# A change to a kernel

A Trainium2 kernel in Tile for eight cores. Each change is traced through the code before it is run; then its result is given, and at the end why.

## The inputs

From the reference program:

~~~python
kernel_name = 'mk_cond_resid_d2_seqx_r2_b13ec0'
~~~

The reference program's inputs, by name, type and shape, before any split over the cores:

~~~text
x: bfloat16 [8, 1024, 512]
cond_512: bfloat16 [8, 256]
L0_cond_weight: bfloat16 [512, 512]
L0_cond_bias: bfloat16 [512]
L0_cond_affine_w: bfloat16 [512, 256]
L0_cond_affine_b: bfloat16 [512]
L1_cond_k_aff_w: bfloat16 [512, 256]
L1_cond_k_aff_b: bfloat16 [512]
L1_cond_k_w: bfloat16 [512, 512]
L1_cond_k_b: bfloat16 [512]
L1_cond_o_aff_w: bfloat16 [512, 256]
L1_cond_o_aff_b: bfloat16 [512]
L1_cond_o_w: bfloat16 [512, 512]
L1_cond_o_b: bfloat16 [512]
~~~

## The kernel

This version passes the check below.

~~~python
import math
from contextlib import ExitStack
from concourse import mybir
from concourse.libnrt import PhysicalAddress, get_dma_mask_from_physical, logical_to_physical_core_id
from concourse.masks import make_identity
F32 = mybir.dt.float32
BF16 = mybir.dt.bfloat16
ACT = mybir.ActivationFunctionType
ALU = mybir.AluOpType
AX = mybir.AxisListType.X
P = 128
B, L, C, H, D = 8, 1024, 512, 16, 32
CT = C // P
CH = 256
NCH = L // CH
NS = 2
CS = CH // 4
NG = 16
ALL = ("core_a", "core_b", "hbm")
SCALE = 1.0 / math.sqrt(D)
BIG = 30000.0
def input_shard_spec():
    return {"x": (ALL, None, None), "cond_512": (ALL, None)}
def kernel(tc, ins, outs):
    nc = tc.nc
    out = outs[0]
    x, cond = ins["x"], ins["cond_512"]
    Ws = [ins["L0_cond_weight"], ins["L1_cond_k_w"], ins["L1_cond_o_w"]]
    As = [ins["L0_cond_affine_w"], ins["L1_cond_k_aff_w"], ins["L1_cond_o_aff_w"]]
    vecs = [ins["L0_cond_affine_b"], ins["L0_cond_bias"], ins["L1_cond_k_aff_b"], ins["L1_cond_k_b"],
            ins["L1_cond_o_aff_b"], ins["L1_cond_o_b"]]
    with ExitStack() as st:
        const = st.enter_context(tc.tile_pool(name="const", bufs=1))
        work = st.enter_context(tc.tile_pool(name="work", bufs=2))
        rcv = st.enter_context(tc.tile_pool(name="rcv", bufs=1))
        psT = st.enter_context(tc.psum_pool(name="psT", bufs=2))
        psX = st.enter_context(tc.psum_pool(name="psX", bufs=3))
        pieces = [(n, 0, P) for n in range(NCH - 1)] + [(NCH - 1, 0, 64), (NCH - 1, 64, P)]
        oall = [const.tile([P, 2, C], BF16, name=f"oall{n}") for n in range(NCH)]
        with tc.manual_schedule():
            body(tc, nc, const, work, psT, psX, oall, x, cond, Ws, As, vecs)
        ev = [rcv.tile([P, B, 2, C], BF16, name=f"ev{n}") for n in range(NCH)]
        pid = nc.sync.partition_id()
        with tc.collective(replica_groups=[list(range(8))], shared_outs=[e[:] for e in ev], sems=2 * len(pieces)) as cc:
            for arm in tc.SwitchCoreId([mybir.EngineType.Pool]):
                rank = arm.logical % 8
                first = arm.logical - rank
                phys = [logical_to_physical_core_id(first + r, arm.node_id_4, trn_type="TRN2") for r in range(8)]
                pa = PhysicalAddress.from_phys(phys[0])
                masks = [get_dma_mask_from_physical(ps, phys[0]) for ps in phys]
                total = [sum(bin(m).count("1") for m in masks[4 * f:4 * f + 4]) for f in range(2)]
                for i, (n, p0, p1) in enumerate(pieces):
                    cc.remote_dma(ev[n][p0:p1, rank], oall[n][p0:p1], remote_sem=cc.sems[2 * i + rank // 4], pid=pa.pnc,
                                  routing_id=pa.rid, dma_engine_mask=masks[rank])
                if rank == 0:
                    for i, (n, p0, p1) in enumerate(pieces):
                        for f in range(2):
                            cc.wait_inc(cc.sems[2 * i + f], total[f], acquire=[ev[n][p0:p1, 4 * f:4 * f + 4]])
            with tc.If(pid == 0):
                for n, p0, p1 in pieces:
                    dst = out[:, CH * n:CH * n + CH, :].rearrange("b (p e) o -> p b (e o)", e=2)
                    for hb in range(2):
                        bs = slice(4 * hb, 4 * hb + 4)
                        nc.sync.dma_start(out=dst[p0:p1, bs], in_=ev[n][p0:p1, bs].rearrange("p b e o -> p b (e o)"))
def body(tc, nc, const, work, psT, psX, oall, x, cond, Ws, As, vecs):
    def tile(shape, dt, name):
        return const.tile(shape, dt, name=name)
    aff = [const.tile([P, CT, 256], BF16, name="aff", bufs=3) for i in range(3)]
    Wn = [const.tile([P, CT, C], BF16, name="Wn", bufs=3) for i in range(3)]
    xs = tile([P, NCH, 2, C], BF16, "xs")
    wbc = tile([P, 256], BF16, "wbc")
    vrow = [tile([8, P], BF16, "vrow0"), tile([12, P], BF16, "vrow1")]
    obr = tile([1, C], BF16, "obr")
    ident = tile([P, P], BF16, "ident")
    ones = tile([P, C], BF16, "ones")
    def ldw(eng, i):
        eng.dma_start(out=Wn[i][:], in_=Ws[i].rearrange("(t p) s -> p t s", p=P))
    def lda(eng, i):
        eng.dma_start(out=aff[i][:], in_=As[i].rearrange("(t p) s -> p t s", p=P))
    def ldv(eng, i):
        r = 4 * (i if i < 2 else i - 2)
        eng.dma_start(out=vrow[i >= 2][r:r + 4, :], in_=vecs[i].rearrange("(t p) -> t p", p=P))
    def ldx(eng, n):
        eng.dma_start(out=xs[:, n], in_=x[0, CH * n:CH * n + CH, :].rearrange("(e p) c -> p e c", p=P))
    warmed = tile([P, CT], F32, "warmed")
    mhalf = tile([P, CT], F32, "mhalf")
    nc.gpsimd.memset(mhalf[:], -0.5)
    nc.vector.memset(ones[:], 1.0)
    make_identity(nc, ident[:])
    wv = Ws[0].rearrange("(t p) s -> p t s", p=P)
    lda(nc.scalar, 0)
    nc.scalar.dma_start(out=Wn[0][:, :, 0:256], in_=wv[:, :, 0:256])
    nc.scalar.activation(warmed[:], mhalf[:], ACT.Exp)
    nc.sync.dma_start(out=wbc[:], in_=cond[0:1, :].to_broadcast([P, 256]))
    ldv(nc.sync, 0)
    ldv(nc.sync, 1)
    nc.sync.dma_start(out=Wn[0][:, :, 256:512], in_=wv[:, :, 256:512])
    ldx(nc.sync, 0)
    lda(nc.sync, 1)
    ldw(nc.sync, 1)
    for i in range(2, 5):
        ldv(nc.sync, i)
    nc.sync.dma_start(out=obr[:], in_=vecs[5].rearrange("(a s) -> a s", a=1))
    ldx(nc.sync, 1)
    lda(nc.sync, 2)
    ldw(nc.sync, 2)
    ldx(nc.sync, 2)
    ldx(nc.sync, 3)
    i16 = tile([P, 16], BF16, "i16")
    blk = tile([P, 8], BF16, "blk")
    mP = tile([P, 4], F32, "mP")
    mB = tile([P, 4], F32, "mB")
    mL = tile([P, 4], F32, "mL")
    B16 = tile([P, P], BF16, "B16")
    E32 = tile([P, D], BF16, "E32")
    vcol = tile([P, 20], F32, "vcol")
    style = tile([P, 3, CT], F32, "style")
    s2 = tile([P, 3, CT], BF16, "s2")
    demod = tile([P, 3, CT], F32, "demod")
    WT = [tile([P, CT, C], BF16, f"WT{i}") for i in range(3)]
    WS = tile([P, CT, C], BF16, "WS")
    Zp = [tile([P, CS, 48], BF16, f"Zp{i}") for i in range(2)]
    x1T = [tile([P, CT, CH], BF16, f"x1T{n}") for n in range(NCH)]
    gains = [1.0 / 16.0, 1.0, 1.0]
    vofs = [0, 8, 16]
    def style_sums(i, t0=0, t1=CT):
        for t in range(t0, t1):
            junk = work.tile([P, 256], BF16, name="junk")
            nc.vector.tensor_tensor_reduce(
                out=junk[:], in0=aff[i][:, t, :], in1=wbc[:], op0=ALU.mult, op1=ALU.add,
                scale=gains[i], scalar=0.0, accum_out=style[:, i, t:t + 1])
    def style_end(i):
        nc.vector.tensor_add(style[:, i, :], style[:, i, :], vcol[:, vofs[i]:vofs[i] + CT])
    def transposes(i, pts):
        for ct in range(CT):
            for ot in range(CT):
                nc.tensor.transpose(pts[ct // 2][:, ct % 2, ot * P:(ot + 1) * P], Wn[i][:, ot, ct * P:(ct + 1) * P],
                                    ident[:])
    def tbanks():
        return [psX.tile([P, 2, C], BF16, name="pX") for _ in range(2)]
    def styled(i, pts):
        for ct, pt in ((0, pts[0]), (2, pts[1]), (1, pts[0]), (3, pts[1])):
            if ct < 2:
                nc.vector.tensor_scalar(out=WT[i][:, ct, :], in0=pt[:, ct % 2, :], scalar1=style[:, i, ct:ct + 1],
                                        scalar2=None, op0=ALU.mult)
            else:
                nc.scalar.activation(WT[i][:, ct, :], pt[:, ct % 2, :], ACT.Copy, scale=style[:, i, ct:ct + 1])
    def squares_s(i, on_act):
        sq = work.tile([P, CT, C], BF16, name="sq")
        nc.vector.tensor_mul(sq[:, 0:2, :], WT[i][:, 0:2, :], WT[i][:, 0:2, :])
        if on_act:
            nc.scalar.activation(sq[:, 2:4, :], WT[i][:, 2:4, :], ACT.Square)
        else:
            nc.vector.tensor_mul(sq[:, 2:4, :], WT[i][:, 2:4, :], WT[i][:, 2:4, :])
        return sq
    def demods(i, sq, rhs):
        pd = psT.tile([P, CT], F32, name="pT")
        for ot in range(CT):
            for ct in range(CT):
                nc.tensor.matmul(pd[:, ot:ot + 1], lhsT=sq[:, ct, ot * P:(ot + 1) * P], rhs=rhs(ct),
                                 start=ct == 0, stop=ct == CT - 1)
        tmp = work.tile([P, CT], F32, name="tmp")
        nc.vector.tensor_scalar(out=tmp[:], in0=pd[:], scalar1=1e-8, scalar2=None, op0=ALU.add)
        nc.gpsimd.tensor_tensor(out=demod[:, i, :], in0=tmp[:], in1=mhalf[:], op=ALU.pow)
    def scaled(i):
        dg = work.tile([P, CT, P], BF16, name="dg", bufs=1)
        for ot in range(CT):
            nc.vector.tensor_scalar(out=dg[:, ot, :], in0=ident[:], scalar1=demod[:, i, ot:ot + 1], scalar2=None,
                                    op0=ALU.mult)
        for ct in range(CT):
            pt = psT.tile([P, 512], F32, name="pT")
            for ot in range(CT):
                nc.tensor.matmul(pt[:, ot * P:(ot + 1) * P], lhsT=Wn[i][:, ot, ct * P:(ct + 1) * P],
                                 rhs=dg[:, ot, :], start=True, stop=True, skip_group_check=True)
            if ct % 2:
                nc.vector.tensor_scalar(out=WT[i][:, ct, :], in0=pt[:], scalar1=style[:, i, ct:ct + 1],
                                        scalar2=None, op0=ALU.mult)
            else:
                nc.scalar.activation(WT[i][:, ct, :], pt[:], ACT.Copy, scale=style[:, i, ct:ct + 1])
    def xpose(n, on_dve=0, xT=None):
        xT = xT or work.tile([P, CT, CH], BF16, name="xT", bufs=3)
        for e in range(2):
            pt = psT.tile([P, CT, P], BF16, name="pT")
            for ct in range(CT):
                nc.tensor.transpose(pt[:, ct, :], xs[:, n, e, ct * P:(ct + 1) * P], ident[:])
            if e < on_dve:
                nc.vector.tensor_copy(out=xT[:, :, e * P:(e + 1) * P], in_=pt[:])
            else:
                nc.scalar.copy(out=xT[:, :, e * P:(e + 1) * P], in_=pt[:])
        return xT
    def evac(out, ps, i, ot, on_dve):
        b = 4 + 8 * i
        if on_dve:
            nc.vector.tensor_scalar(out=out, in0=ps, scalar1=demod[:, i, ot:ot + 1], scalar2=vcol[:, b + ot:b + ot + 1],
                                    op0=ALU.mult, op1=ALU.add)
        else:
            nc.scalar.activation(out, ps, ACT.Identity, bias=vcol[:, b + ot:b + ot + 1], scale=demod[:, i, ot:ot + 1])
    def l0_mm(n, xT, o2, ps=None):
        ps = ps or psT.tile([P, 2, CH], F32, name="pT")
        for k in range(2):
            ot = 2 * o2 + k
            for ct in range(CT):
                nc.tensor.matmul(ps[:, k, :], lhsT=WT[0][:, ct, ot * P:(ot + 1) * P], rhs=xT[:, ct, :],
                                 start=ct == 0, stop=ct == CT - 1)
        return ps
    def l0_evac(ps, o2, dve=()):
        y = work.tile([P, 2, CH], BF16, name="y", bufs=3)
        for k in range(2):
            evac(y[:, k, :], ps[:, k, :], 0, 2 * o2 + k, k in dve)
        return y
    def l0_end(n, xT, o2, y):
        nc.vector.tensor_scalar(out=y[:], in0=y[:], scalar1=-256.0, scalar2=256.0, op0=ALU.max, op1=ALU.min)
        nc.vector.tensor_add(x1T[n][:, 2 * o2:2 * o2 + 2, :], y[:], xT[:, 2 * o2:2 * o2 + 2, :])
    kTs, Lt = {}, {}
    def kproj_mm(n, o2, ps=None):
        if o2 == 0:
            kTs[n] = work.tile([P, CT, CH], BF16, name="kT")
        ps = ps or psT.tile([P, 2, CH], F32, name="pT")
        for k in range(2):
            ot = 2 * o2 + k
            for ct in range(CT):
                nc.tensor.matmul(ps[:, k, :], lhsT=WT[1][:, ct, ot * P:(ot + 1) * P], rhs=x1T[n][:, ct, :],
                                 start=ct == 0, stop=ct == CT - 1)
        return ps
    def kproj_evac(n, o2, ps, on_dve=False):
        for k in range(2):
            ot = 2 * o2 + k
            evac(kTs[n][:, ot, :], ps[:, k, :], 1, ot, on_dve)
    def select(n, s):
        kv = kTs[n][:].rearrange("p i (s c w) -> p i s c w", s=2, c=4)
        ps = psT.tile([P, 4, CT, 32], F32, name="pT")
        for r in range(4):
            for c in range(4):
                nc.tensor.matmul(ps[32 * c:32 * c + 32, r], lhsT=ident[:, 32 * r:32 * r + 32],
                                 rhs=kv[:, :, s, c, :], start=True, stop=True, skip_group_check=True)
        nc.scalar.copy(out=Zp[n % 2][:, 32 * s:32 * s + 32, 0:16].rearrange("p t (i r) -> p r i t", r=4), in_=ps[:])
    def expand(n, s, pool=1):
        Lt[n, s] = work.tile([P, 32, 4, 16], BF16, name="L", bufs=3)
        for c in range(4):
            eng = nc.gpsimd if c < pool else nc.vector
            eng.tensor_scalar(out=Lt[n, s][:, :, c, :], in0=Zp[n % 2][:, 32 * s:32 * s + 32, 0:16],
                                    scalar1=mL[:, c:c + 1], scalar2=None, op0=ALU.mult)
    def scores(n, s):
        px = psX.tile([P, 2, 512], F32, name="pX")
        for g in range(NG):
            for e in range(2):
                t = 32 * s + 2 * g + e
                nc.tensor.matmul(px[64 * e:64 * e + 64, g // 8, 48 * (g % 8):48 * (g % 8) + 48],
                                 lhsT=Lt[n, s][:, 2 * g + e].rearrange("p c j -> p (c j)"), rhs=Zp[n % 2][:, t, :],
                                 start=g % 8 == 0, stop=False, skip_group_check=True)
        return px, px[:, :, 0:384].rearrange("p k (g w) -> p k g w", w=48)
    def maxes(n, s, px, sv):
        nm = work.tile([P, 2, 8], BF16, name="nm", bufs=3)
        nc.vector.tensor_reduce(out=nm[:], in_=sv[:, :, :, 0:16], axis=AX, op=ALU.max, negate=True)
        dm = work.tile([P, NG, 16], BF16, name="dm", bufs=3)
        nc.vector.tensor_tensor(out=dm[:], in0=i16[:].unsqueeze(1).to_broadcast([P, NG, 16]),
                                in1=nm[:].rearrange("p k g -> p (k g)").unsqueeze(2).to_broadcast([P, NG, 16]),
                                op=ALU.mult)
        Vn = V[(NS * n + s) % 3]
        nc.scalar.copy(out=Vn[:, :, 0:32].rearrange("p (k g) d -> p k g d", k=2), in_=sv[:, :, :, 16:48])
        return dm, Vn
    V = [tile([P, NG, 33], BF16, f"V{i}") for i in range(3)]
    def exps(px, sv, dm, Vn):
        for k in range(2):
            nc.tensor.matmul(sv[:, k, :, 0:16], lhsT=B16[:], rhs=dm[:, 8 * k:8 * k + 8, :], start=False, stop=True,
                             skip_group_check=True)
        pbd = work.tile([P, NG, 2, 4, 8], BF16, name="pbd", bufs=3)
        for c in range(4):
            nc.scalar.activation(pbd[:, :, :, c, :].rearrange("p (k g) e i -> p k g i e", k=2),
                                 sv[:, :, :, 0:16].rearrange("p k g (i e) -> p k g i e", e=2), ACT.Exp,
                                 bias=mB[:, c:c + 1], scale=SCALE)
        return px, pbd, Vn
    aTs = {}
    def attn(n, s, px, pbd, Vn):
        if s == 0:
            aTs[n] = work.tile([P, 8, P], BF16, name="aT")
        for g in range(NG):
            for e in range(2):
                es = slice(64 * e, 64 * e + 64)
                nc.tensor.matmul(px[es, g // 8, 33 * (g % 8):33 * (g % 8) + 33],
                                 lhsT=pbd[es, g].rearrange("p e c i -> p (e c i)"), rhs=Vn[es, g, :],
                                 start=True, stop=True, skip_group_check=True)
    def norm(n, s, px):
        av = px[:, :, 0:264].rearrange("p k (g d) -> p k g d", d=33)
        rd = work.tile([P, 2, 8], F32, name="rd")
        nc.vector.reciprocal(rd[:], av[:, :, :, 32])
        an = work.tile([P, 2, 8, D], BF16, name="an")
        nc.vector.tensor_tensor(out=an[:], in0=av[:, :, :, 0:32], in1=rd[:].unsqueeze(3).to_broadcast([P, 2, 8, D]),
                                op=ALU.mult)
        nc.vector.transpose(out=aTs[n][:].rearrange("p i (s c u) -> p s u c i", s=2, c=4)[:, s],
                            in_=an[:].rearrange("p k g d -> p (k g d)"))
    pos = {}
    def resid(n, p0=0, p1=P, po=None):
        if po is None:
            px = psX.tile([P, 2, C], F32, name="pX")
            po = [px[:, 0], px[:, 1]]
        pos[n] = po
        xv = x1T[n][:].rearrange("p f (w g) -> p f g w", g=2)
        for g in range(2):
            nc.tensor.matmul(po[g][p0:p1, :], lhsT=ones[0:1, p0:p1], rhs=obr[:], start=True, stop=False,
                             skip_group_check=True)
            for ft in range(CT):
                nc.tensor.matmul(po[g][p0:p1, ft * P:(ft + 1) * P], lhsT=xv[:, ft, g, p0:p1], rhs=ident[:],
                                 start=False, stop=False, skip_group_check=True)
    def oproj(n, i0, i1, p0=0, p1=P):
        po = pos[n]
        for i in range(i0, i1):
            for g in range(2):
                gs = slice(64 * g, 64 * g + 64)
                w = WT[2] if i % 2 == g else WS
                nc.tensor.matmul(po[g][p0:p1, :], lhsT=aTs[n][gs, i, p0:p1], rhs=w[gs, i // 2, :],
                                 start=False, stop=i == 7, skip_group_check=True)
    def oend(n, p0=0, p1=P):
        po = pos[n]
        nc.scalar.copy(out=oall[n][p0:p1, 0], in_=po[0][p0:p1, :])
        nc.vector.tensor_copy(out=oall[n][p0:p1, 1], in_=po[1][p0:p1, :])
    def one_bank(pool, nm):
        return pool.tile([P, 512], F32, name=nm)
    def half(ps):
        return ps[:].rearrange("p (k t) -> p k t", k=2)
    def spin(ps, k):
        for _ in range(k):
            nc.tensor.matmul(ps, lhsT=ones[:, 0:P], rhs=ones[:], start=True, stop=True, skip_group_check=True)
    with nc.allow_low_precision("sums of one 1 and zeros"):
        nc.vector.tensor_reduce(out=i16[:], in_=ident[:].rearrange("p (a q) -> p q a", q=16), axis=AX, op=ALU.add)
        nc.vector.tensor_reduce(out=blk[:], in_=ident[:].rearrange("p (a q) -> p a q", q=16), axis=AX, op=ALU.add)
        nc.vector.tensor_reduce(out=E32[:], in_=ident[:].rearrange("p (a q) -> p q a", q=D), axis=AX, op=ALU.add)
    nc.vector.tensor_reduce(out=mP[:], in_=blk[:].rearrange("p (a t) -> p t a", t=4), axis=AX, op=ALU.add)
    nc.vector.tensor_scalar(out=mB[:], in0=mP[:], scalar1=BIG, scalar2=-BIG, op0=ALU.mult, op1=ALU.add)
    nc.vector.tensor_reduce(out=mL[:], in_=blk[:].rearrange("p (a t) -> p a t", t=2), axis=AX, op=ALU.add)
    nc.vector.tensor_copy(out=B16[:].rearrange("p (a q) -> p a q", q=16), in_=blk[:].unsqueeze(2).to_broadcast([P, 8, 16]))
    for i in range(3):
        nc.gpsimd.memset(V[i][:, :, 32:33], 1.0)
    def zpack(n):
        nc.gpsimd.tensor_copy(out=Zp[n][:, :, 16:48], in_=E32[:].unsqueeze(1).to_broadcast([P, CS, D]))
    zpack(0)
    spin(one_bank(psT, "pT")[:], 9)
    pv = psT.tile([P, 8], BF16, name="pT")
    nc.tensor.transpose(pv[:], vrow[0][:], ident[0:8, 0:8])
    style_sums(0)
    nc.vector.tensor_copy(out=vcol[:, 0:8], in_=pv[:])
    style_end(0)
    pt = tbanks()
    transposes(0, pt)
    styled(0, pt)
    xT = {0: xpose(0)}
    pb = half(one_bank(psX, "pX"))
    spin(pb.rearrange("p k t -> p (k t)"), 6)
    sq0 = squares_s(0, False)
    style_sums(1, 0, 2)
    pa = l0_mm(0, xT[0], 0)
    demods(0, sq0, lambda ct: ones[:, 0:1])
    style_sums(1, 2, 4)
    pw = psT.tile([P, 12], BF16, name="pT")
    nc.tensor.transpose(pw[:], vrow[1][:], ident[0:12, 0:12])
    nc.vector.tensor_copy(out=vcol[:, 8:20], in_=pw[:])
    style_end(1)
    pt = tbanks()
    transposes(1, pt)
    ya = l0_evac(pa, 0)
    l0_mm(0, xT[0], 1, pb)
    xT[1] = work.tile([P, CT, CH], BF16, name="xT", bufs=3)
    styled(1, pt)
    yb = l0_evac(pb, 1, (0, 1))
    l0_end(0, xT[0], 0, ya)
    l0_end(0, xT[0], 1, yb)
    sq1 = squares_s(1, True)
    xpose(1, 0, xT[1])
    pa, pb = half(one_bank(psX, "pX")), half(one_bank(psX, "pX"))
    spin(pb.rearrange("p k t -> p (k t)"), 4)
    kproj_mm(0, 0, pa)
    demods(1, sq1, lambda ct: ones[:, 0:1])
    kproj_mm(0, 1, pb)
    zpack(1)
    kproj_evac(0, 0, pa)
    kproj_evac(0, 1, pb, True)
    pa, pb = half(one_bank(psX, "pX")), half(one_bank(psX, "pX"))
    l0_mm(1, xT[1], 0, pa)
    select(0, 0)
    expand(0, 0, 0)
    l0_mm(1, xT[1], 1, pb)
    ya = l0_evac(pa, 0)
    select(0, 1)
    yb = l0_evac(pb, 1, (0, 1))
    l0_end(1, xT[1], 0, ya)
    l0_end(1, xT[1], 1, yb)
    style_sums(2)
    style_end(2)
    nc.vector.tensor_mul(s2[:, 2, :], style[:, 2, :], style[:, 2, :])
    sq2 = work.tile([P, CT, C], BF16, name="sq")
    wt2 = tile([P, 2, C], BF16, "wt2")
    pt2 = []
    def sq2_part():
        for ct in range(2):
            nc.scalar.activation(sq2[:, ct, :], pt2[0][:, ct, :], ACT.Square)
        nc.vector.tensor_copy(out=wt2[:], in_=pt2[0][:, 2:4, :])
        nc.gpsimd.tensor_mul(sq2[:, 2:4, :], wt2[:], wt2[:])
    def period(h, prev):
        n, s = divmod(h, 2)
        nxt, nxt2 = n + 1 < NCH, n + 2 < NCH
        px, sv = scores(n, s)
        dm, Vn = maxes(n, s, px, sv)
        if prev:
            attn(*divmod(h - 1, 2), *prev)
        if s == 0:
            if nxt:
                kproj_evac(n + 1, 0, kproj_mm(n + 1, 0))
        elif nxt:
            select(n + 1, 0)
        nxtprev = exps(px, sv, dm, Vn)
        if prev:
            norm(*divmod(h - 1, 2), prev[0])
        if s == 0:
            expand(n, 1, n < 2)
            if nxt:
                kproj_evac(n + 1, 1, kproj_mm(n + 1, 1))
            if n == 0:
                xT[2] = xpose(2, 2)
                pt2.append(psX.tile([P, CT, C], BF16, name="pX"))
                transposes(2, [pt2[0][:, 0:2], pt2[0][:, 2:4]])
                sq2_part()
            elif n == 1:
                scaled(2)
                for g in range(2):
                    gs, gt = slice(64 * g, 64 * g + 64), slice(64 - 64 * g, 128 - 64 * g)
                    nc.sync.dma_start(out=WS[gs], in_=WT[2][gt])
            else:
                resid(n - 1)
                oproj(n - 1, 0, 8 if n == 3 else 4)
                if n == 3:
                    oend(n - 1)
            if n + 3 < NCH:
                xT[n + 3] = xpose(n + 3, 2)
        else:
            if nxt:
                expand(n + 1, 0, n < 1)
            if nxt2:
                ya = l0_evac(l0_mm(n + 2, xT[n + 2], 0), 0)
            if n == 0:
                demods(2, sq2, lambda ct: s2[:, 2, ct:ct + 1])
            elif n == 1:
                resid(0)
                oproj(0, 0, 4)
            elif n == 2:
                oproj(1, 4, 8)
                oend(1)
            if nxt2:
                yb = l0_evac(l0_mm(n + 2, xT[n + 2], 1), 1, (1,))
                l0_end(n + 2, xT[n + 2], 0, ya)
                l0_end(n + 2, xT[n + 2], 1, yb)
            if n == 1:
                oproj(0, 4, 8)
                oend(0)
            if nxt:
                select(n + 1, 1)
        return nxtprev
    prev = None
    for h in range(2 * NCH):
        prev = period(h, prev)
    n = NCH - 1
    resid(n, 0, 64, [one_bank(psT, "pT"), one_bank(psT, "pT")])
    oproj(n, 0, 8, 0, 64)
    attn(n, 1, *prev)
    norm(n, 1, prev[0])
    oend(n, 0, 64)
    resid(n, 64, P, [one_bank(psX, "pX"), one_bank(psX, "pX")])
    oproj(n, 0, 8, 64, P)
    oend(n, 64, P)
~~~

## The check

Each version is built for the chip and then run in the instruction-level simulator with its race detector on. The run must end, and the outputs must be finite and agree with the reference within bounds. A version can fail by a data race, a semaphore race, a deadlock, NaN or inf, wrong values, a read of memory that it has not written, or a refusal by the build. The simulator fills memory that was never written with NaN and refuses most reads of bytes that still belong to an earlier tile. Tile gives a tile its slot at its first write; tiles of one tag take their slots in the order in which the code first writes them, while other ready work may be reordered; a deadlock over slots is found when the kernel is built. The race detector takes semaphore waits and drains, with what follows from them, as order. Queue order serves between TensorE's matmuls and transposes, except in the row-tile case below; on another engine it does not order a compute instruction's write after an earlier compute instruction's read, whatever the distance. It also counts as data races, when nothing orders them, two engines on one PSUM bank and 32-partition quadrant, reads included; two matmuls from different row tiles of one tiling mode into one bank and quadrant; and two Pool instructions in which different Q7 cores both read or both write the same 16 partitions, the cores being counted from each operand's start partition. A wait on an engine's compute instruction covers its earlier compute instructions. Most reads of SBUF or PSUM bytes last written under another tensor's name are refused, padding included.

## Change 1, to the kernel above

~~~diff
--- before.py
+++ after.py
@@ -33,8 +33,8 @@
         const = st.enter_context(tc.tile_pool(name="const", bufs=1))
         work = st.enter_context(tc.tile_pool(name="work", bufs=2))
         rcv = st.enter_context(tc.tile_pool(name="rcv", bufs=1))
-        psT = st.enter_context(tc.psum_pool(name="psT", bufs=2))
-        psX = st.enter_context(tc.psum_pool(name="psX", bufs=3))
+        psT = st.enter_context(tc.psum_pool(name="psT", bufs=4))
+        psX = st.enter_context(tc.psum_pool(name="psX", bufs=2))
         pieces = [(n, 0, P) for n in range(NCH - 1)] + [(NCH - 1, 0, 64), (NCH - 1, 64, P)]
         oall = [const.tile([P, 2, C], BF16, name=f"oall{n}") for n in range(NCH)]
         with tc.manual_schedule():
@@ -70,7 +70,7 @@
     xs = tile([P, NCH, 2, C], BF16, "xs")
     wbc = tile([P, 256], BF16, "wbc")
     vrow = [tile([8, P], BF16, "vrow0"), tile([12, P], BF16, "vrow1")]
-    obr = tile([1, C], BF16, "obr")
+    obr = tile([P, C], BF16, "obr")
     ident = tile([P, P], BF16, "ident")
     ones = tile([P, C], BF16, "ones")
     def ldw(eng, i):
@@ -100,12 +100,12 @@
     ldw(nc.sync, 1)
     for i in range(2, 5):
         ldv(nc.sync, i)
-    nc.sync.dma_start(out=obr[:], in_=vecs[5].rearrange("(a s) -> a s", a=1))
     ldx(nc.sync, 1)
     lda(nc.sync, 2)
     ldw(nc.sync, 2)
     ldx(nc.sync, 2)
     ldx(nc.sync, 3)
+    nc.sync.dma_start(out=obr[:], in_=vecs[5].rearrange("(a s) -> a s", a=1).to_broadcast([P, C]))
     i16 = tile([P, 16], BF16, "i16")
     blk = tile([P, 8], BF16, "blk")
     mP = tile([P, 4], F32, "mP")
@@ -137,7 +137,7 @@
                 nc.tensor.transpose(pts[ct // 2][:, ct % 2, ot * P:(ot + 1) * P], Wn[i][:, ot, ct * P:(ct + 1) * P],
                                     ident[:])
     def tbanks():
-        return [psX.tile([P, 2, C], BF16, name="pX") for _ in range(2)]
+        return [psT.tile([P, 2, C], BF16, name="pT") for _ in range(2)]
     def styled(i, pts):
         for ct, pt in ((0, pts[0]), (2, pts[1]), (1, pts[0]), (3, pts[1])):
             if ct < 2:
@@ -234,12 +234,13 @@
                 nc.tensor.matmul(ps[32 * c:32 * c + 32, r], lhsT=ident[:, 32 * r:32 * r + 32],
                                  rhs=kv[:, :, s, c, :], start=True, stop=True, skip_group_check=True)
         nc.scalar.copy(out=Zp[n % 2][:, 32 * s:32 * s + 32, 0:16].rearrange("p t (i r) -> p r i t", r=4), in_=ps[:])
-    def expand(n, s, pool=1):
-        Lt[n, s] = work.tile([P, 32, 4, 16], BF16, name="L", bufs=3)
+    Lb = [tile([P, 32, 4, 16], BF16, f"L{i}") for i in range(3)]
+    def expand(n, s, on_pool):
+        Lt[n, s] = lt = Lb[(2 * n + s) % 3]
         for c in range(4):
-            eng = nc.gpsimd if c < pool else nc.vector
-            eng.tensor_scalar(out=Lt[n, s][:, :, c, :], in0=Zp[n % 2][:, 32 * s:32 * s + 32, 0:16],
-                                    scalar1=mL[:, c:c + 1], scalar2=None, op0=ALU.mult)
+            eng = nc.gpsimd if c in on_pool else nc.vector
+            qs = slice(32 * c, 32 * c + 32)
+            eng.tensor_copy(out=lt[qs, :, c, :], in_=Zp[n % 2][qs, 32 * s:32 * s + 32, 0:16])
     def scores(n, s):
         px = psX.tile([P, 2, 512], F32, name="pX")
         for g in range(NG):
@@ -290,18 +291,16 @@
         nc.vector.transpose(out=aTs[n][:].rearrange("p i (s c u) -> p s u c i", s=2, c=4)[:, s],
                             in_=an[:].rearrange("p k g d -> p (k g d)"))
     pos = {}
-    def resid(n, p0=0, p1=P, po=None):
-        if po is None:
-            px = psX.tile([P, 2, C], F32, name="pX")
-            po = [px[:, 0], px[:, 1]]
-        pos[n] = po
+    def resid(n, p0=0, p1=P, po=None, bias=False):
+        pos[n] = po = po or [one_bank(psT, "pT"), one_bank(psT, "pT")]
         xv = x1T[n][:].rearrange("p f (w g) -> p f g w", g=2)
         for g in range(2):
-            nc.tensor.matmul(po[g][p0:p1, :], lhsT=ones[0:1, p0:p1], rhs=obr[:], start=True, stop=False,
-                             skip_group_check=True)
+            if bias:
+                nc.tensor.matmul(po[g][p0:p1, :], lhsT=ones[0:1, p0:p1], rhs=obr[0:1, :], start=True, stop=False,
+                                 skip_group_check=True)
             for ft in range(CT):
                 nc.tensor.matmul(po[g][p0:p1, ft * P:(ft + 1) * P], lhsT=xv[:, ft, g, p0:p1], rhs=ident[:],
-                                 start=False, stop=False, skip_group_check=True)
+                                 start=ft == 0 and not bias, stop=False, skip_group_check=True)
     def oproj(n, i0, i1, p0=0, p1=P):
         po = pos[n]
         for i in range(i0, i1):
@@ -310,6 +309,9 @@
                 w = WT[2] if i % 2 == g else WS
                 nc.tensor.matmul(po[g][p0:p1, :], lhsT=aTs[n][gs, i, p0:p1], rhs=w[gs, i // 2, :],
                                  start=False, stop=i == 7, skip_group_check=True)
+    def oend_bias(n):
+        for g in range(2):
+            nc.vector.tensor_add(oall[n][:, g], pos[n][g][:], obr[:])
     def oend(n, p0=0, p1=P):
         po = pos[n]
         nc.scalar.copy(out=oall[n][p0:p1, 0], in_=po[0][p0:p1, :])
@@ -334,6 +336,8 @@
     def zpack(n):
         nc.gpsimd.tensor_copy(out=Zp[n][:, :, 16:48], in_=E32[:].unsqueeze(1).to_broadcast([P, CS, D]))
     zpack(0)
+    for lt in Lb:
+        nc.gpsimd.memset(lt[:], 0.0)
     spin(one_bank(psT, "pT")[:], 9)
     pv = psT.tile([P, 8], BF16, name="pT")
     nc.tensor.transpose(pv[:], vrow[0][:], ident[0:8, 0:8])
@@ -366,34 +370,29 @@
     l0_end(0, xT[0], 1, yb)
     sq1 = squares_s(1, True)
     xpose(1, 0, xT[1])
-    pa, pb = half(one_bank(psX, "pX")), half(one_bank(psX, "pX"))
+    pa, pb = half(one_bank(psT, "pT")), half(one_bank(psX, "pX"))
     spin(pb.rearrange("p k t -> p (k t)"), 4)
     kproj_mm(0, 0, pa)
     demods(1, sq1, lambda ct: ones[:, 0:1])
     kproj_mm(0, 1, pb)
-    zpack(1)
     kproj_evac(0, 0, pa)
     kproj_evac(0, 1, pb, True)
-    pa, pb = half(one_bank(psX, "pX")), half(one_bank(psX, "pX"))
+    pa, pb = half(one_bank(psT, "pT")), half(one_bank(psT, "pT"))
     l0_mm(1, xT[1], 0, pa)
     select(0, 0)
-    expand(0, 0, 0)
+    expand(0, 0, (3,))
     l0_mm(1, xT[1], 1, pb)
     ya = l0_evac(pa, 0)
+    yb = l0_evac(pb, 1)
     select(0, 1)
-    yb = l0_evac(pb, 1, (0, 1))
     l0_end(1, xT[1], 0, ya)
-    l0_end(1, xT[1], 1, yb)
-    style_sums(2)
-    style_end(2)
-    nc.vector.tensor_mul(s2[:, 2, :], style[:, 2, :], style[:, 2, :])
     sq2 = work.tile([P, CT, C], BF16, name="sq")
     wt2 = tile([P, 2, C], BF16, "wt2")
-    pt2 = []
-    def sq2_part():
-        for ct in range(2):
-            nc.scalar.activation(sq2[:, ct, :], pt2[0][:, ct, :], ACT.Square)
-        nc.vector.tensor_copy(out=wt2[:], in_=pt2[0][:, 2:4, :])
+    def square2():
+        pts = tbanks()
+        transposes(2, pts)
+        nc.scalar.activation(sq2[:, 0:2, :], pts[0][:], ACT.Square)
+        nc.vector.tensor_copy(out=wt2[:], in_=pts[1][:])
         nc.gpsimd.tensor_mul(sq2[:, 2:4, :], wt2[:], wt2[:])
     def period(h, prev):
         n, s = divmod(h, 2)
@@ -402,23 +401,25 @@
         dm, Vn = maxes(n, s, px, sv)
         if prev:
             attn(*divmod(h - 1, 2), *prev)
+        if h == 0:
+            l0_end(1, xT[1], 1, yb)
         if s == 0:
+            if prev:
+                norm(*divmod(h - 1, 2), prev[0])
             if nxt:
-                kproj_evac(n + 1, 0, kproj_mm(n + 1, 0))
-        elif nxt:
-            select(n + 1, 0)
-        nxtprev = exps(px, sv, dm, Vn)
-        if prev:
-            norm(*divmod(h - 1, 2), prev[0])
-        if s == 0:
-            expand(n, 1, n < 2)
-            if nxt:
-                kproj_evac(n + 1, 1, kproj_mm(n + 1, 1))
+                k0 = kproj_mm(n + 1, 0)
+                k1 = kproj_mm(n + 1, 1)
+                kproj_evac(n + 1, 0, k0)
+                kproj_evac(n + 1, 1, k1)
+            out = exps(px, sv, dm, Vn)
+            expand(n, 1, (0, 1, 2, 3) if n < 2 else ())
+            if nxt2:
+                xT[n + 2] = xpose(n + 2, 2)
             if n == 0:
-                xT[2] = xpose(2, 2)
-                pt2.append(psX.tile([P, CT, C], BF16, name="pX"))
-                transposes(2, [pt2[0][:, 0:2], pt2[0][:, 2:4]])
-                sq2_part()
+                square2()
+                style_sums(2)
+                style_end(2)
+                nc.vector.tensor_mul(s2[:, 2, :], style[:, 2, :], style[:, 2, :])
             elif n == 1:
                 scaled(2)
                 for g in range(2):
@@ -428,41 +429,43 @@
                 resid(n - 1)
                 oproj(n - 1, 0, 8 if n == 3 else 4)
                 if n == 3:
-                    oend(n - 1)
-            if n + 3 < NCH:
-                xT[n + 3] = xpose(n + 3, 2)
+                    oend_bias(n - 1)
         else:
             if nxt:
-                expand(n + 1, 0, n < 1)
-            if nxt2:
-                ya = l0_evac(l0_mm(n + 2, xT[n + 2], 0), 0)
+                select(n + 1, 0)
+            if n == 2:
+                oproj(1, 4, 8)
+            out = exps(px, sv, dm, Vn)
             if n == 0:
                 demods(2, sq2, lambda ct: s2[:, 2, ct:ct + 1])
-            elif n == 1:
-                resid(0)
-                oproj(0, 0, 4)
-            elif n == 2:
-                oproj(1, 4, 8)
-                oend(1)
+            if nxt:
+                expand(n + 1, 0, (0, 1, 2, 3) if n < 2 else ())
+            norm(*divmod(h - 1, 2), prev[0])
+            if n == 2:
+                oend_bias(1)
             if nxt2:
-                yb = l0_evac(l0_mm(n + 2, xT[n + 2], 1), 1, (1,))
+                pa = l0_mm(n + 2, xT[n + 2], 0)
+                pb = l0_mm(n + 2, xT[n + 2], 1)
+                ya = l0_evac(pa, 0)
+                yb2 = l0_evac(pb, 1, (1,))
                 l0_end(n + 2, xT[n + 2], 0, ya)
-                l0_end(n + 2, xT[n + 2], 1, yb)
-            if n == 1:
-                oproj(0, 4, 8)
-                oend(0)
+                l0_end(n + 2, xT[n + 2], 1, yb2)
             if nxt:
                 select(n + 1, 1)
-        return nxtprev
+            if n == 1:
+                resid(0)
+                oproj(0, 0, 8)
+                oend_bias(0)
+        return out
     prev = None
     for h in range(2 * NCH):
         prev = period(h, prev)
     n = NCH - 1
-    resid(n, 0, 64, [one_bank(psT, "pT"), one_bank(psT, "pT")])
+    resid(n, 0, 64, bias=True)
     oproj(n, 0, 8, 0, 64)
     attn(n, 1, *prev)
     norm(n, 1, prev[0])
     oend(n, 0, 64)
-    resid(n, 64, P, [one_bank(psX, "pX"), one_bank(psX, "pX")])
+    resid(n, 64, P, bias=True)
     oproj(n, 0, 8, 64, P)
     oend(n, 64, P)
~~~

### Trace

1. The hunks in order.
 - Pools: psT goes from 2 to 4 buffers and psX from 3 to 2.
 - `obr` becomes [P, C]. Its load is a broadcast, moved behind the x loads on sync.
 - `tbanks` takes two pT tiles instead of two pX tiles.
 - `expand` writes fixed tiles `Lb[0..2]` with partition-quadrant copies; the `mL` masks go.
 - `resid` takes pT banks and makes the bias matmul optional. `oend_bias` adds `obr` on VectorE.
 - Three Pool memsets clear `Lb`, placed after `zpack(0)`.
 - Preamble: some banks move to psT, `zpack(1)` is deleted, style 2 work moves, `square2` replaces `sq2_part`.
 - `period` is reordered, and in the tail the two `resid` calls take `bias=True` in place of their bank lists.

2. PSUM space. pT tiles are at most 2 KiB: [P, 2, C] BF16 is 2·512·2 = 2048 bytes. A pX tile [P, 2, 512] F32 is 4096 bytes, two banks. The sum is 4·1 + 2·2 = 8 banks, which is exactly all of PSUM. It fits. In SBUF the three L tiles keep their 4096 bytes each, and `obr` keeps its 1 KiB per partition.

3. Can pT run out in the preamble? At `transposes(1, pt)` the live tiles are `pa`, still waiting for `l0_evac(pa, 0)`, and the two transpose banks. `pd` has been read into `tmp` and `pw` into `vcol`. That is three of four slots, given a free pool; the former code also held `pa` in two slots across `pd` and `pw`, so allocation from the free slots is what it used. Closed.

4. Can pT run out in the periods? At h=4, `resid(1)` keeps two banks through h=5, while `select(3, 0)` takes one more; `oend_bias(1)` then frees the two before `select(3, 1)`. At h=3, `pa`, `pb` and `select(2, 1)` are all read out by earlier lines before `resid(0)`. The tail has two banks for partitions 0–63 and two for 64–127, four in all. No cycle is visible.

5. psX with two buffers: `scores` at h holds one tile while the tile of h−1 lives until `norm(h-1)`. That norm stands inside period h in both branches, ahead of the scores of h+1. The preamble's two `pb` tiles are read out before h=0's scores or have earlier readers. Closed.

6. `resid` without bias: for each g the first matmul has `start=ft == 0 and not bias`, writing columns 0–127. By the Trainium skill's PSUM page, this clears the bits of the whole bank over the written quadrants, so ft = 1..3 overwrite their own columns and `oproj` accumulates. The bias comes from `obr` on all 128 partitions in `oend_bias`. In the tail, `obr[0:1, :]` is partition 0 of the same broadcast. The values agree.

7. `expand` values: `blk[p, a]` marks p // 16 = a, and `mL` sums pairs, so `mL[p, c]` is 1 only for p // 32 = c. Copying partitions 32c to 32c+31 into column block c of a zeroed tile gives the same data. The slot index (2n+s) % 3 runs 0, 1, 2, 0, 1, 2, 0, 1, and every reuse rewrites the same quadrants, so the zeros elsewhere stay.

8. Pool cores: memset of `lt` puts cores 6 and 7 on partitions 96–127, while the copy with c = 3 starts at partition 96 and counts from core 0. Is the pair ordered? The later `demod` pow on Pool follows the memsets; ACT's evacuation waits for it, then `select` and its ACT copy into `Zp[0]`, and the Pool copy waits for that copy. A wait on the pow covers the memsets, so for `expand(0, 0, (3,))` it is ordered. The four copies of `expand(0, 1, ...)` touch disjoint quadrants. Against `sq2`'s multiply the bytes differ; whether partitions alone would count is not settled by the printed lines as a certain race.

9. Names in `period`: `yb` is only read there (the local is `yb2`), so the closure finds the preamble's value at h=0. `l0_end(1, xT[1], 1, yb)` precedes `kproj_mm(1, 0)`, which reads `x1T[1]`. `out` is a local name. `xT[2]` is made at h=0 and used at h=1, `xT[3]` at h=2 and h=3. `style[:, 2]`, `s2` and `sq2` are written at h=0 before `demods(2, ...)` at h=1. Sound.

10. The removed line: who now writes `Zp[1][:, :, 16:48]`? `Zp` has two tiles of [P, CS, 48] with CS = 64. The writers are `select`, whose ACT copy goes to `Zp[n % 2][:, 32 * s:32 * s + 32, 0:16]`, and `zpack(n)`, which writes `Zp[n][:, :, 16:48]`. After the change only `zpack(0)` is called; the added lines contain no other `zpack` and no other write into `Zp`. For tile 1, columns 16–47 of all 64 t entries have no writer.

11. Are they read? At h=0 and h=1, n=0, and only `Zp[0]` is used by `scores`. At h=1, `select(1, 0)` and `select(1, 1)` fill `Zp[1]` columns 0–15, and `expand(1, 0)` reads only those. At h=2, `scores(1, 0)` has `rhs=Zp[n % 2][:, t, :]` with n % 2 = 1 and t = 0..31: all 48 columns, including 16–47. `Zp1` is a const tile under its own name, and no earlier tile provides its data. The first such matmul, g = 0, e = 0, t = 0, reads 32 never-written elements on each of 128 partitions.

12. The consequence if the read went on: columns 16:48 of `sv` hold the expanded values, `maxes` copies them into `Vn`, and `attn` spreads NaN to the outputs. The same would recur at h=3, 6 and 7.

13. Weighing: banks, values and slots close. The riskiest open item is the Pool core rule in step 8, only possible. The missing `zpack(1)` is certain on every schedule and is met at h=2. The forecast is a failing run, on a read of never-written bytes of `Zp1`, with NaN as its trace.

Verdict before the run: it reads memory that it has not written, or goes out of bounds (chance of passing: 3 in 100).

### Result

The version read memory that it had not written, or went out of bounds.

~~~text
concourse.bass_interp.WorkerFailure: Worker process crashed during simulation: 1 (exit code 1), 2 (exit code 1), 3 (exit code 1), 4 (exit code 1), 5 (exit code 1), 6 (exit code 1), 7 (exit code 1), 8 (exit code 1)
Worker 1 raised RuntimeError: Attempt to read data for sbuf tensor Zp1_171 (id: 41) accessed memory that's partially uninitialized
(The other workers' errors are in this exception's `raised`, and on stderr.)
~~~

## Trying a fix

Steps 10 and 11 found it: `Zp1_171` is `Zp[1]`, whose columns 16–47 lost their only writer with `zpack(1)`. Restore that beside `zpack(0)`, ahead of the pows that order it before quadrant copies. Step 8's Pool pairs, full `sq2` multiply and third pow, are split by quadrant too.

~~~diff
--- before.py
+++ after.py
@@ -162,5 +162,6 @@
         tmp = work.tile([P, CT], F32, name="tmp")
         nc.vector.tensor_scalar(out=tmp[:], in0=pd[:], scalar1=1e-8, scalar2=None, op0=ALU.add)
-        nc.gpsimd.tensor_tensor(out=demod[:, i, :], in0=tmp[:], in1=mhalf[:], op=ALU.pow)
+        for q in ([slice(0, P)] if i < 2 else [slice(32 * c, 32 * c + 32) for c in range(4)]):
+            nc.gpsimd.tensor_tensor(out=demod[q, i, :], in0=tmp[q, :], in1=mhalf[q, :], op=ALU.pow)
     def scaled(i):
         dg = work.tile([P, CT, P], BF16, name="dg", bufs=1)
@@ -337,4 +338,5 @@
         nc.gpsimd.tensor_copy(out=Zp[n][:, :, 16:48], in_=E32[:].unsqueeze(1).to_broadcast([P, CS, D]))
     zpack(0)
+    zpack(1)
     for lt in Lb:
         nc.gpsimd.memset(lt[:], 0.0)
@@ -394,5 +396,7 @@
         nc.scalar.activation(sq2[:, 0:2, :], pts[0][:], ACT.Square)
         nc.vector.tensor_copy(out=wt2[:], in_=pts[1][:])
-        nc.gpsimd.tensor_mul(sq2[:, 2:4, :], wt2[:], wt2[:])
+        for c in range(4):
+            qs = slice(32 * c, 32 * c + 32)
+            nc.gpsimd.tensor_mul(sq2[qs, 2:4, :], wt2[qs], wt2[qs])
     def period(h, prev):
         n, s = divmod(h, 2)
~~~

`zpack(1)` fills columns 16–47 before `scores(1, 0)`. Full-width Pool work now ends with the second pow, which `kproj_evac`, `select` and the Zp copy order before the first quadrant copy. Every later Pool instruction starts at 32c and uses cores 0 and 1 on the same partitions. No tile is added, and the build already passed its slot test. The remaining risk is a race or value fault that the early stop at h=2 hid. Chance of passing: 82 in 100.

The patched version passed the check.

The patch cures the fault: `zpack(1)` writes columns 16 to 47 of `Zp[1]` again, and the run reached its end with values that agree, though not on a chip. It gives up the deletion of that line and turns two Pool instructions into four each. No message reported a Pool race, and no run tested the two quadrant hunks alone, so their need is not proven.

## Why change 1 failed

A tile's columns need a writer of their own before a read that spans them; by the check's rule, memory never written is NaN, and most reads of it, this matmul's among them, are refused. Before the change, `zpack(1)` stood ahead of the periods and Tile made the later matmuls wait for it.

A chip would be harmed too: those columns bring the values into `sv[:, :, :, 16:48]`, from which `maxes` fills `Vn`. Leftover bytes there make the attention output wrong (not run).

The trace in hindsight. The forecast before the first run was right, by the right cause. Steps 10 and 11 decided it, and their counts hold.

Step 8 left a doubt open about Pool cores in the multiply for `sq2`. The patched version splits that multiply and the third pow by quadrant, so its pass does not tell whether the full-width forms would be reported as races. The failing run reported only the unwritten read. That the slots of steps 3 to 5 do not deadlock is borne out already by the failing version: a deadlock over slots is found when the kernel is built, and that version reached the simulation.

To carry over. When a diff reorders a preamble and drops a one-time initialisation of one of several alternating tiles, list the writers of every column range of each tile and compare them with the widest read, at the first trip that uses that tile.
